# Edge-sort payload products in the rank stage: edge-major interleaved payload pieces, full-word column masks kept in PSUM, and half-group hand-offs between engines

A Trainium2 kernel in raw Bass, reviewed for correctness before it was run.

## The reference

~~~python
import numpy as np
import jax
import jax.numpy as jnp
def _softmax(x, axis=-1):
    return jax.nn.softmax(x, axis=axis)
def _gelu(x):
    return jax.nn.gelu(x, approximate=True)
def _silu(x):
    return jax.nn.silu(x)
def _sigmoid(x):
    return jax.nn.sigmoid(x)
def _layernorm(x, axis=-1, eps=1e-05):
    m = jnp.mean(x, axis=axis, keepdims=True)
    v = jnp.var(x, axis=axis, keepdims=True)
    return (x - m) / jnp.sqrt(v + eps)
def _scatter_add(tgt, idx, src, axis=0):
    return tgt.at[idx].add(src)
def _segment_sum(src, seg, n):
    return jax.ops.segment_sum(src, seg, n)
kernel_name = 'mk_gps_d1_gnn_r16_dc8996'
def setup_inputs(seed: int=0):
    np.random.seed(seed)
    _w = jnp.asarray
    def _rec_inputs():
        import jax
        import jax.numpy as jnp
        _gk = jax.random.key(seed)
        x = -0.0002117 + 1 * jax.random.normal(jax.random.fold_in(_gk, 1), (6250, 256), jnp.float32)
        src = jax.random.randint(jax.random.fold_in(_gk, 2), (100000,), 0, 6250, jnp.int32)
        dst = jax.random.randint(jax.random.fold_in(_gk, 3), (100000,), 0, 6250, jnp.int32)
        _o = jnp.argsort(dst, stable=True)
        src = src[_o]
        dst = dst[_o]
        edge_weight = jax.random.uniform(jax.random.fold_in(_gk, 12), (100000,), jnp.float32, 0.0, 1)
        return (x, src, dst, edge_weight)
    x, src, dst, edge_weight = _rec_inputs()
    def _L0_gnn_setup():
        import jax, jax.numpy as jnp
        import numpy as np
        N_NODES = 6250
        N_EDGES = 200000
        D_IN = 256
        D_OUT = 256
        key = jax.random.key(seed)
        k1, k2, k3, k4, k5, k6 = jax.random.split(key, 6)
        x = jax.random.normal(k1, (N_NODES, D_IN), dtype=jnp.float32)
        edge_row = jax.random.randint(k2, (N_EDGES,), 0, N_NODES, dtype=jnp.int32)
        edge_col = jax.random.randint(k3, (N_EDGES,), 0, N_NODES, dtype=jnp.int32)
        edge_val = jax.random.uniform(k4, (N_EDGES,), dtype=jnp.float32)
        bound = 1.0 / np.sqrt(D_IN)
        W = jax.random.uniform(k5, (D_OUT, D_IN), minval=-bound, maxval=bound, dtype=jnp.float32)
        b = jax.random.uniform(k6, (D_OUT,), minval=-bound, maxval=bound, dtype=jnp.float32)
        return {'x': x, 'edge_row': edge_row, 'edge_col': edge_col, 'edge_val': edge_val, 'W': W, 'b': b}
    _L0_gnn_all = _L0_gnn_setup()
    _L0_gnn_in = {k: v for k, v in _L0_gnn_all.items() if k in ('W', 'b')}
    del _L0_gnn_all
    def _L0_mix_setup():
        import jax, jax.numpy as jnp
        import numpy as np
        NUM_HEADS = 8
        key = jax.random.key(seed)
        ks = jax.random.split(key, 5)
        B, N, C = (8, 1024, 256)
        x = jax.random.normal(ks[0], (B, N, C), dtype=jnp.float32)
        Wq = jax.random.normal(ks[1], (C, C), dtype=jnp.float32) * 0.02
        Wkv = jax.random.normal(ks[2], (2 * C, C), dtype=jnp.float32) * 0.02
        Wproj = jax.random.normal(ks[3], (C, C), dtype=jnp.float32) * 0.02
        bproj = jnp.zeros((C,), dtype=jnp.float32)
        return {'x': x, 'Wq': Wq, 'Wkv': Wkv, 'Wproj': Wproj, 'bproj': bproj}
    _L0_mix_all = _L0_mix_setup()
    _L0_mix_in = {k: v for k, v in _L0_mix_all.items() if k in ('Wq', 'Wkv', 'Wproj', 'bproj')}
    del _L0_mix_all
    def _L0_ffn_setup():
        import jax, jax.numpy as jnp
        import numpy as np
        B, S, D, H, E, K = (8, 512, 256, 1024, 8, 2)
        key = jax.random.key(seed)
        ks = jax.random.split(key, 7)
        s_in = 1.0 / np.sqrt(D)
        s_hid = 1.0 / np.sqrt(H)
        return {'x': jax.random.normal(ks[0], (B, S, D), dtype=jnp.float32), 'Wg': jax.random.uniform(ks[1], (E, D), jnp.float32, -s_in, s_in), 'bg': jax.random.uniform(ks[2], (E,), jnp.float32, -s_in, s_in), 'W1': jax.random.uniform(ks[3], (E, H, D), jnp.float32, -s_in, s_in), 'b1': jax.random.uniform(ks[4], (E, H), jnp.float32, -s_in, s_in), 'W2': jax.random.uniform(ks[5], (E, D, H), jnp.float32, -s_hid, s_hid), 'b2': jax.random.uniform(ks[6], (E, D), jnp.float32, -s_hid, s_hid)}
    _L0_ffn_all = _L0_ffn_setup()
    _L0_ffn_in = {k: v for k, v in _L0_ffn_all.items() if k in ('Wg', 'bg', 'W1', 'b1', 'W2', 'b2')}
    del _L0_ffn_all
    return {'x': x, 'src': src, 'dst': dst, 'edge_weight': edge_weight, 'L0_gnn_W': _L0_gnn_in['W'], 'L0_gnn_b': _L0_gnn_in['b'], 'L0_mix_Wq': _L0_mix_in['Wq'], 'L0_mix_Wkv': _L0_mix_in['Wkv'], 'L0_mix_Wproj': _L0_mix_in['Wproj'], 'L0_mix_bproj': _L0_mix_in['bproj'], 'L0_ffn_Wg': _L0_ffn_in['Wg'], 'L0_ffn_bg': _L0_ffn_in['bg'], 'L0_ffn_W1': _L0_ffn_in['W1'], 'L0_ffn_b1': _L0_ffn_in['b1'], 'L0_ffn_W2': _L0_ffn_in['W2'], 'L0_ffn_b2': _L0_ffn_in['b2']}
def reference(x, src, dst, edge_weight, L0_gnn_W, L0_gnn_b, L0_mix_Wq, L0_mix_Wkv, L0_mix_Wproj, L0_mix_bproj, L0_ffn_Wg, L0_ffn_bg, L0_ffn_W1, L0_ffn_b1, L0_ffn_W2, L0_ffn_b2):
    import jax
    import jax.numpy as jnp
    def _L0_gnn_ref(x, edge_row, edge_col, edge_val, W, b):
        import jax, jax.numpy as jnp
        import numpy as np
        N_NODES = 6250
        N_EDGES = 200000
        D_IN = 256
        D_OUT = 256
        gathered = edge_val[:, None] * x[edge_col]
        agg = jax.ops.segment_sum(gathered, edge_row, num_segments=N_NODES)
        return jnp.einsum('nd,od->no', agg, W) + b
    def _L0_mix_ref(x, Wq, Wkv, Wproj, bproj):
        import jax, jax.numpy as jnp
        import numpy as np
        NUM_HEADS = 8
        B, N, C = x.shape
        h = NUM_HEADS
        d = C // h
        q = jnp.einsum('bnc,oc->bno', x, Wq).reshape(B, N, h, d).transpose(0, 2, 1, 3)
        kv = jnp.einsum('bnc,oc->bno', x, Wkv).reshape(B, N, 2, h, d)
        k = kv[:, :, 0].transpose(0, 2, 1, 3)
        v = kv[:, :, 1].transpose(0, 2, 1, 3)
        q = jax.nn.elu(q) + 1.0
        k = jax.nn.elu(k) + 1.0
        k_sum = k.sum(axis=2)
        D_inv = 1.0 / jnp.maximum(jnp.einsum('bhnd,bhd->bhn', q, k_sum), 1e-06)
        context = jnp.einsum('bhnd,bhne->bhde', k, v)
        attn = jnp.einsum('bhnd,bhde->bhne', q, context) * D_inv[..., None]
        out = attn.transpose(0, 2, 1, 3).reshape(B, N, C)
        out = jnp.einsum('bnc,oc->bno', out, Wproj) + bproj
        return out
    def _L0_ffn_ref(x, Wg, bg, W1, b1, W2, b2):
        import jax, jax.numpy as jnp
        import numpy as np
        B, S, D, H, E, K = (8, 512, 256, 1024, 8, 2)
        gate_scores = jnp.einsum('bsd,ed->bse', x, Wg) + bg
        topk_scores, topk_idx = jax.lax.top_k(gate_scores, K)
        topk_probs = jax.nn.softmax(topk_scores, axis=-1)
        combine = jnp.sum(topk_probs[..., None] * jax.nn.one_hot(topk_idx, E, dtype=x.dtype), axis=-2)
        out = jnp.zeros_like(x)
        for e in range(E):
            h = jax.nn.relu(jnp.einsum('bsd,hd->bsh', x, W1[e]) + b1[e])
            y = jnp.einsum('bsh,dh->bsd', h, W2[e]) + b2[e]
            out = out + combine[..., e:e + 1] * y
        return out
    xn = _layernorm(x, axis=-1)
    x = x + _L0_gnn_ref(xn, src, dst, edge_weight, L0_gnn_W, L0_gnn_b) + _L0_mix_ref(xn[None], L0_mix_Wq, L0_mix_Wkv, L0_mix_Wproj, L0_mix_bproj)[0]
    x = x + _L0_ffn_ref(_layernorm(x, axis=-1)[None], L0_ffn_Wg, L0_ffn_bg, L0_ffn_W1, L0_ffn_b1, L0_ffn_W2, L0_ffn_b2)[0]
    return x
_drawn_inputs = setup_inputs
def setup_inputs(seed=0):
    import zlib
    import numpy as np
    out = dict(_drawn_inputs(seed))
    spreads = {'L0_mix_bproj': (0.0, 0.1)}
    factors = {'L0_mix_Wq': 8.0,
     'L0_mix_Wkv': 8.0,
     'L0_mix_Wproj': 8.0,
     'L0_ffn_bg': 2.765,
     'L0_ffn_b1': 8.0,
     'L0_ffn_b2': 7.214}
    for name, (base, spread) in spreads.items():
        noise = np.random.default_rng([zlib.crc32(name.encode()), seed]).standard_normal(out[name].shape)
        drawn = base * np.exp(spread * noise) if base else spread * noise
        out[name] = jnp.asarray(drawn.astype(out[name].dtype))
    for name, factor in factors.items():
        out[name] = (out[name] * factor).astype(out[name].dtype)
    return out
~~~

## The kernel before

This version passed the check below.

Parts that the change does not touch are left out, as marked.

~~~python
import numpy as np
import concourse.bass as bass
from concourse import mybir
from contextlib import ExitStack
F32, F16, I32, U32, U16 = (mybir.dt.float32, mybir.dt.float16, mybir.dt.int32, mybir.dt.uint32, mybir.dt.uint16)
ALU = mybir.AluOpType
ACT = mybir.ActivationFunctionType
AX = mybir.AxisListType
P = 128
N, D = 6250, 256
NT = -(-N // P)
TAIL = N - (NT - 1) * P
NP = NT * P
BR = 2 * P
NB = -(-N // BR)
E = 100000
EF = E // P
ER = E - EF * P
GT, NG = 28, 28
EC = GT * NG
RUN, SC, PC = 8, 32, 4
KG, RPT = SC // RUN, P // RUN
AR = 4
RUNS = (E + NG // AR * NB * (RUN - 1)) // RUN
ETM = (RUNS + NB * (RPT - 1)) // RPT
UG, RB, HG, OG, BG, LEAD = 12, 8, 6, 5, 3, 5
GAIN = 6
ET = -(-ETM // (2 * UG)) * 2 * UG
assert EC > EF and GT * P + 2 * NB * (RUN - 1) <= SC * P and 4 * BR <= 2048 and NG % AR == 0
NE, H, TOP = 8, 1024, 2
MT = (TOP * N + NE * (P - 1)) // P
HB = H // P
DH = D // P
HEAD = 32
EPS = 1e-5
DEN_MIN = 1e-6
MISC = 3776
REC = 2440
CH = DH * NE * H // 1024
ROW = 2 * D + 2 * NE
# ... lines 41 to 73 left out
def build(nc, A, out):
    ctx = ExitStack()
    with ctx:
        c = Core()
        c.sem = nc.alloc_semaphore
        sb = lambda name, n, dt=F32: ctx.enter_context(nc.sbuf_tensor(name, [P, n], dt))
# ... lines 80 to 96 left out
        ps = ctx.enter_context(nc.psum_tensor("ps", [P, 8 * 512], F32))
# ... lines 98 to 104 left out
        dram = lambda name, shape, dt=F32: nc.dram_tensor(name, shape, dt).ap()
# ... lines 106 to 118 left out
def rank(nc, c, A):
    big, misc, rec = Arena(c.big, 32768), Arena(c.misc, MISC), Arena(c.rec, REC)
    rec.t = c.rec[:, :].bitcast(F32)
    hots = big.take(NB * EC, F16)
    onehot = matrix(hots, NB, EC)
    pick1 = matrix(big.take(NB * P, F16), NB, P)
    band = big.take(5 * P, F16)
    before_f, differ = big.take(P), big.take(P)
    mask_at = big.at
    mask, upto, base = (big.take(EC) for _ in range(3))
    place = c.pos[:, 0:EC].bitcast(F32)
    hi16, blk16 = (big.take(EC, F16) for _ in range(2))
    lo16 = blk16
    blk_at = big.at
    blk_i, low_i, high_i = (big.take(EC, I32) for _ in range(3))
    int1, int2, int3 = (a.bitcast(I32) for a in (mask, upto, base))
    KR = SC * P // RUN
    kio = big.take(KR, F16)
# ... lines 137 to 141 left out
    inreal, tiles_f, end = (big.take(2) for _ in range(3))
    tiles_i = big.take(2, I32)
    dd16 = matrix(big.take(2 * NG, F16), NG, 2)
    few = big.take(2, F16)
    zeros = big.take(P * PC // 2)
    ones_row = big.take(P)
    most2, clamp, s_f, both = (big.take(4) for _ in range(4))
    bits = big.take(2, I32)
    eps = big.take(2)
    lift = big.take(1)
    src_at = big.at
    src, dst, wgt = (big.take(EC, I32) for _ in range(3))
    pieces = big.take(PC * EC * 2, F16).rearrange("p (k n a) -> p k n a", k=PC, a=2)
    pairs = pieces.bitcast(I32)[:, :, :, 0]
    slot_no = matrix(big.take(P * GT, F16), P, GT)
    col_no = big.take(SC, F16)
    junk = [matrix(big.take(D), 1, D) for _ in range(4)]
    ring = Arena(c.big, 32768)
    slot_hot = [matrix(ring.take(P * GT, F16), P, GT) for _ in range(2)]
    col_hot = [matrix(ring.take(SC * GT, F16), GT, SC) for _ in range(2)]
    prod = [ring.take(PC * SC * GT, F16).rearrange("p (n k c) -> p n k c", k=PC, c=SC) for _ in range(2)]
    masks = [ring.take(SC * GT, U16) for _ in range(2)]
    assert ring.at <= NB * EC // 2
    TR = -(-ET // P)
    late = Arena(c.big, 32768)
    late.at = ring.at
    assert ring.at + TR * P * 2 <= NB * EC // 2 + NB * P // 2 and TR * P * 2 <= 3 * EC
    c.loaded = [matrix(at(0, TR * P * 2).bitcast(F16), TR, P * PC) for at in (
        lambda a, n: c.big[:, mask_at:mask_at + n], lambda a, n: c.big[:, blk_at:blk_at + n],
        lambda a, n: c.big[:, src_at:src_at + n], lambda a, n: late.take(n))]
    prod32 = [p.bitcast(I32) for p in prod]
    tile_no = rec.take(ET)
    started = rec.take(ET, F16)
    blk_row = rec.take(ET, I32)
    kconst, shifted = misc.take(NG * KG), misc.take(NG * KG)
    slot16, col16 = (misc.take(EC, F16) for _ in range(2))
    to = misc.take(NG * KG, I32)
    what = [misc.take(SC * PC, F16) for _ in range(4)]
    less, var, std, rstd, nbias = (misc.take(NT) for _ in range(5))
    wz = matrix(misc.take(DH * D), DH, D)
    xn = [misc.take(D) for _ in range(2)]
    zo = [misc.take(2 * D, F16) for _ in range(2)]
    xT = [matrix(misc.take(D), DH, P) for _ in range(2)]
    counts, row = c.wide[0], c.wide[1]
    prefix = [c.wide[u] for u in (1, 2, 0)]
    firsts, begins, diffs = c.bank[4][:, 0:NG], c.bank[4][:, 64:65], c.bank[4][:, 128:128 + NG]
    sort_ps = [c.bank[u][:, 0:PC * SC] for u in range(2)]
    tr_ps = [c.bank[4 + u][:, 0:D] for u in range(2)]
    z_ps = [c.bank[6 + u][:, 0:D] for u in range(2)]
    dest_at = matrix(c.bank[6][:, 0:2 * NG * KG], NG * KG, 2)
    Z = NT // (NG // 4)
    share = lambda i: range(i // 4 * Z + i % 4 * 2, i // 4 * Z + min(i % 4 * 2 + 2, Z))
    XC = 7
    HALF, EARLY = NT // 2, 26
    def passed(e, sem, m):
        if m >= 2:
            e.wait_ge(sem, m - 1)
    def stored(e, sems, m):
        if m >= 2:
            e.wait_ge(sems[m % 2], 16 * (m // 2))
    S = lambda name: c.sem("rank_" + name)
# ... lines 203 to 205 left out
    s_preset, s_x0, s_zero, s_g, s_c, s_k, s_cast = map(S, ("preset", "xzero", "zero", "gpsimd", "vector", "consts", "cast"))
    s_hot, s_cnt, s_runs, s_sta, s_end, s_row, s_blkrow, s_delta, s_diff, s_base = map(S, (
        "hot", "counts", "runs", "starts", "end", "row", "blkrow", "delta", "diff", "base"))
    s_pre, s_pos, s_ind, s_indg, s_dest, s_to, s_low, s_int, s_piece = map(S, (
        "prefix", "pos", "ind", "ind_gpsimd", "dest", "to", "low", "ints", "pieces"))
    s_std, s_norm, s_xn, s_tr, s_xt, s_z, s_zh, s_zo = map(S, ("std", "norm", "xn", "tr", "xt", "z", "zhigh", "zo"))
    s_max, s_mt, s_mr, s_mb, s_scale, s_whi, s_wlo = map(S, ("max", "most_t", "most_r", "most_b", "scale", "whigh", "wlow"))
    s_zs, s_xs = [S("zstore0"), S("zstore1")], [S("xstore0"), S("xstore1")]
    s_col, s_mask, s_hots, s_prod, s_sorted, s_what = map(S, ("colhot", "colmask", "slothot", "prod", "sorted", "what"))
    s_sc = [S(f"scatter{u}") for u in range(4)]
    cols = [(0, 512), (512, EC)]
    one = lambda a: a.rearrange("p (a t) -> p a t", a=1)
    twice = lambda a: a.rearrange("p (n a) -> p n a", a=1).to_broadcast([P, EC, 2])
    grouped = lambda a: matrix(a, NG, GT)
    areas = c.rec_d[0:AR * ET * RPT, :].rearrange("(a t s) w -> t a (s w)", a=AR, s=RPT)
    last = NT - 1
    ON_GPSIMD = [g for g in range(NG) if g % 7 in (1, 3, 5)]
    ON_VECTOR = [g for g in range(NG) if g not in ON_GPSIMD]
    reach_at = [2 + g * 22 // NG for g in range(NG)]
    with nc.Block(no_gpsimd_drain=True) as block:
        @block.sync
        def _(e):
            def edges_in(t, a, sem):
                e.dma_start(t[:, 0:EF], a[0:EF * P].rearrange("(p t) -> p t", p=P)).then_inc(sem, 16)
                if sem is s_src:
                    e.wait_ge(s_preset, 3)
                e.dma_start(t[0:ER, EF:EF + 1], a[EF * P:E].rearrange("(p t) -> p t", t=1)).then_inc(sem, 16)
            edges_in(src, A["src"], s_src)
            edges_in(wgt, A["edge_weight"].bitcast(I32), s_load)
            edges_in(dst, A["dst"], s_load)
            e.dma_start(wz, A["gnn_wT"]).then_inc(s_wz, 16)
# ... lines 237 to 244 left out
            for t in range(0, ET, P):
                k = min(P, ET - t)
                e.dma_start(areas[t:t + k], blank[0:k, :].rearrange("p (a w) -> p a w", a=1).to_broadcast(
                    [k, AR, P * PC])).then_inc(s_blank, 16)
            e.dma_start(c.z_d[0:P, :], blank).then_inc(s_blank, 16)
            e.wait_ge(s_blkrow, 1)
            e.dma_start(c.blk_d, blk_row[0:1, :]).then_inc(s_out, 16)
            def store(i):
# ... lines 253 to 274 left out
        def _(e):
# ... lines 276 to 319 left out
            def scatter(i):
                e.wait_ge(s_what, i + 1)
                for n in range(KG):
                    k = i * KG + n
# ... lines 324 to 331 left out
        def _(e):
            v = Chain(e, s_c)
            e.memset(src[:, EF:EC], NP + P).then_inc(s_preset, 1)
            e.memset(dst[:, EF:EC], 0).then_inc(s_preset, 1)
            e.memset(wgt[:, EF:EC], 0).then_inc(s_preset, 1)
            e.memset(c.acc[:, last * D:], 0.0).then_inc(s_x0, 1)
            e.memset(zeros, 0.0).then_inc(s_zero, 1)
# ... lines 339 to 354 left out
            e.wait_ge(s_load, 64)
            e.tensor_reduce(most2[:, 0:1], wgt.bitcast(F32), AX.X, ALU.max, apply_absolute_value=True).then_inc(s_max, 1)
            e.wait_ge(s_cnt, 1)
            v.link(e.tensor_tensor_scan(upto, mask, counts[:, 0:EC], 0.0, ALU.mult, ALU.add))
# ... lines 359 to 385 left out
            e.tensor_copy(c.before, before_f).then_inc(s_cast, 1)
            v.link(e.scalar_tensor_tensor(out=first_at, in0=first_run, scalar=float(RUN), in1=offset, op0=ALU.mult, op1=ALU.add))
            v.link(e.tensor_tensor(grouped(base), first_at.rearrange("p (g a) -> p g a", a=1).to_broadcast([P, NG, GT]),
                                   grouped(base), ALU.add))
            v.link(e.tensor_copy(hi16, base))
            v.add(e.tensor_tensor(lo16, base, hi16, ALU.subtract))
            e.wait_ge(s_diff, 1)
            v.link(e.tensor_copy(dd16[:, :, 0], diffs))
            v.add(e.tensor_tensor(dd16[:, :, 1], diffs, dd16[:, :, 0], ALU.subtract))
            v.sync()
            e.nop().then_inc(s_base, 1)
            def gains(n):
# ... lines 398 to 401 left out
                elif n == 1:
                    e.wait_ge(s_mt, 1)
                    v.link(e.tensor_reduce(clamp[0:2, 0:1], c.bank[7][0:2, 0:P], AX.X, ALU.max))
                    v.link(e.tensor_scalar(clamp[0:2, 0:1], clamp[0:2, 0:1], 2.0 ** -60, 2.0 ** 60, ALU.max, ALU.min))
                    v.link(e.tensor_scalar(bits[0:2, 0:1], clamp[0:2, 0:1].bitcast(I32), 0x7F800000, None, ALU.bitwise_and))
                    v.add(e.tensor_scalar(s_f[0:2, 0:1].bitcast(I32), bits[0:2, 0:1], -1.0, (254.0 + GAIN) * 2 ** 23, ALU.mult, ALU.add))
                    v.link(e.tensor_scalar(s_f[0:2, 1:2].bitcast(I32), bits[0:2, 0:1], GAIN * 2 ** 23, None, ALU.subtract))
                    v.add(e.tensor_scalar(both[0:2, 0:2], c.ident[0:2, 0:2], s_f[0:2, 0:1], None, ALU.mult))
                    e.tensor_scalar(both[0:2, 2:4], c.ident[0:2, 0:2], s_f[0:2, 1:2], None, ALU.mult).then_inc(s_mr, 1)
                else:
                    e.wait_ge(s_mb, 1)
                    v.add(e.tensor_copy(c.gscale, c.bank[7][:, 256:258]))
                    v.link(e.tensor_copy(both, c.bank[7][:, 256:260]))
                    e.tensor_tensor(c.gain, both[:, 2:3], both[:, 3:4], ALU.mult).then_inc(s_scale, 1)
            def moments(n):
                part = slice(0, HALF) if n == 0 else slice(HALF, NT)
                e.wait_ge(s_std, n + 1)
                v.link(e.reciprocal(rstd[:, part], std[:, part]))
                e.scalar_tensor_tensor(out=nbias[:, part], in0=less[:, part], scalar=16.0, in1=rstd[:, part],
                                       op0=ALU.mult, op1=ALU.mult).then_inc(s_norm, 1)
            def whole(n):
                if n == 0:
                    e.tensor_scalar(int3, dst, 3, None, ALU.bitwise_and).then_inc(s_low, 1)
                elif n == 1:
                    e.wait_ge(s_low, 1)
                    e.scalar_tensor_tensor(out=pieces[:, 1, :, :], in0=twice(int3), scalar=float(BR), in1=twice(low_i),
                                           op0=ALU.mult, op1=ALU.add).then_inc(s_int, 1)
                elif n == 2:
                    e.tensor_scalar(high_i, dst, 2, None, ALU.logical_shift_right).then_inc(s_int, 1)
                else:
                    e.wait_ge(s_whi, 1)
                    e.scalar_tensor_tensor(out=pieces[:, 3, :, :], in0=twice(wgt.bitcast(F32)), scalar=c.gscale[:, 0:1],
                                           in1=pieces[:, 2, :, :], op0=ALU.mult, op1=ALU.subtract).then_inc(s_wlo, 1)
            def indicate(n):
                k = ON_VECTOR.index(n)
                if k >= 2:
                    e.wait_ge(s_dest, ON_VECTOR[k - 2] + 1)
                e.tensor_scalar(ind_v[k % 2], kio, first_run[:, n:n + 1], None, ALU.is_ge).then_inc(s_ind, 1)
            e.wait_ge(s_g, 16)
            for b in range(NB):
                e.wait_ge(s_pre, b + 1)
                e.copy_predicated(place, onehot[:, b, :].bitcast(U16), prefix[b % 3][:, 0:EC]).then_inc(s_pos, 1)
                if b in (0, 2, 4):
                    gains(b // 2)
                if b in (5, 6, 7, 12):
# ... lines 447 to 452 left out
                e.wait_ge(s_pos, b + 1)
            v.link(e.tensor_copy(int1, place))
            v.add(e.tensor_scalar(blk_i, int1, 10, None, ALU.logical_shift_right))
            v.add(e.tensor_scalar(int2, int1, RUN - 1, None, ALU.bitwise_and))
            e.wait_ge(s_int, 1)
            v.link(e.tensor_scalar(int3, int1, 3, P - 1, ALU.logical_shift_right, ALU.bitwise_and))
            v.add(e.scalar_tensor_tensor(out=col16, in0=blk_i, scalar=float(RUN), in1=int2, op0=ALU.mult, op1=ALU.add))
            v.link(e.tensor_copy(slot16, int3))
            e.wait_ge(s_piece, 1)
            e.wait_ge(s_wlo, 1)
            def column(i):
                across = lambda a: a.rearrange("p (n a) -> p n a", a=1)
                e.tensor_tensor(col_hot[i % 2], one(col_no).to_broadcast([P, GT, SC]),
                                across(col16[:, i * GT:(i + 1) * GT]).to_broadcast([P, GT, SC]), ALU.is_equal).then_inc(s_col, 1)
            def hot(i):
                u = i % 2
                if i >= 2:
                    e.wait_ge(s_sorted, i - 1)
                edges = slice(i * GT, (i + 1) * GT)
                e.tensor_tensor(slot_hot[u], slot_no, one(slot16[:, edges]).to_broadcast([P, P, GT]), ALU.is_equal).then_inc(s_hots, 1)
                if i == 0:
                    e.wait_ge(s_dest, NG)
                    v.link(e.tensor_tensor(shifted, dest_at[:, :, 0], kconst, ALU.add))
                    e.tensor_tensor(to, dest_at[:, :, 1], shifted, ALU.add).then_inc(s_to, 1)
                if i == 8:
                    moments(1)
                e.wait_ge(s_mask, i + 1)
                e.tensor_tensor(prod32[u], masks[u].bitcast(I32).rearrange("p (n k c) -> p n k c", n=GT, k=1).to_broadcast([P, GT, PC, SC // 2]),
                                pairs[:, :, edges].rearrange("p k (n c) -> p n k c", c=1).to_broadcast([P, GT, PC, SC // 2]),
                                ALU.bitwise_and).then_inc(s_prod, 1)
                if i < NG - 1:
                    column(i + 1)
                for m in share(i):
                    e.wait_ge(s_zh, m + 1)
                    e.scalar_tensor_tensor(out=zo[m % 2][:, D:2 * D], in0=z_ps[m % 2], scalar=c.gscale[:, 1:2],
                                           in1=zo[m % 2][:, 0:D], op0=ALU.mult, op1=ALU.subtract).then_inc(s_zo, 1)
            column(0)
            for i in range(NG):
                hot(i)
        @block.scalar
        def _(e):
            e.wait_ge(s_k, 2)
            e.copy(pick1, c.ident[:, 0:NB].rearrange("p (t a) -> p t a", a=1).to_broadcast([P, NB, P])).then_inc(s_pick, 1)
            root = 1.0 / 16.0
            def total(t):
                if t >= 2:
                    e.wait_ge(s_sum, t - 1)
                e.activation(junk[t % 2], c.acc3[:, t:t + 1, :], ACT.Copy, scale=-root / D, accum_out=less[:, t:t + 1]).then_inc(s_sum, 1)
            def square(t):
                e.wait_ge(s_sum, t + 1)
                if t >= 2:
                    e.wait_ge(s_sq, t - 1)
                e.activation(junk[2 + t % 2], c.acc3[:, t:t + 1, :], ACT.Square, bias=less[:, t:t + 1], scale=root,
                             accum_out=var[:, t:t + 1]).then_inc(s_sq, 1)
            def deviation(n):
                part = slice(0, HALF) if n == 0 else slice(HALF, NT)
                e.wait_ge(s_sq, NT if n else HALF)
                e.activation(std[:, part], var[:, part], ACT.Sqrt, bias=eps[:, 0:1]).then_inc(s_std, 1)
            e.wait_ge(s_c, 2)
            for k in range(XC // 2 + 1):
                e.wait_ge(s_x[k], 16)
                n = range(k * XC, min(k * XC + XC, HALF))
                for t in n:
                    total(t)
                for t in n:
                    square(t)
            deviation(0)
            e.wait_ge(s_scale, 1)
            e.activation(pieces[:, 2, :, :], twice(wgt.bitcast(F32)), ACT.Copy, scale=c.gscale[:, 0:1]).then_inc(s_whi, 1)
            e.wait_ge(s_int, 2)
            e.activation(pieces[:, 0, :, :], twice(high_i), ACT.Identity, bias=lift[:, 0:1], scale=4.0).then_inc(s_piece, 1)
            def norm(m):
                if m in (0, HALF):
                    e.wait_ge(s_norm, 2 if m else 1)
                passed(e, s_tr, m)
                e.activation(xn[m % 2], c.acc3[:, m:m + 1, :], ACT.Identity, bias=nbias[:, m:m + 1],
                             scale=rstd[:, m:m + 1]).then_inc(s_xn, 1)
            def turned(m):
                e.wait_ge(s_tr, m + 1)
                passed(e, s_z, m)
                stored(e, s_xs, m)
                e.copy(xT[m % 2], matrix(tr_ps[m % 2], DH, P)).then_inc(s_xt, 1)
            def high(m):
                e.wait_ge(s_z, m + 1)
                stored(e, s_zs, m)
                e.activation(zo[m % 2][:, 0:D], z_ps[m % 2], ACT.Copy, scale=c.gscale[:, 1:2]).then_inc(s_zh, 1)
            rest = [(f, t) for k in range(XC // 2, XC) for f in (total, square) for t in range(max(HALF, k * XC), k * XC + XC)]
            e.wait_ge(s_x[XC - 1], 32)
            for k in range(XC // 2 + 1, XC - 1):
                e.wait_ge(s_x[k], 16)
            for f, t in rest[:EARLY]:
                f(t)
            for m in share(0):
                norm(m)
            def mask(i):
                e.wait_ge(s_col, i + 1)
                if i >= 2:
                    e.wait_ge(s_prod, i - 1)
                e.activation(matrix(masks[i % 2], GT, SC), col_hot[i % 2], ACT.Copy, scale=65535.0).then_inc(s_mask, 1)
            e.wait_ge(s_row, 1)
            e.activation(blk_row[0:1, :], row[0:1, 0:ET], ACT.Copy, scale=float(BR * D // P)).then_inc(s_blkrow, 1)
            mask(0)
            def evict(i):
                e.wait_ge(s_sorted, i + 1)
                if i >= 4:
                    e.wait_ge(s_sc[i % 4], 16 * KG * (i // 4))
                e.copy(what[i % 4].rearrange("p (c k) -> p c k", k=PC),
                       matrix(sort_ps[i % 2], PC, SC).rearrange("p k c -> p c k")).then_inc(s_what, 1)
            def sorting(i):
                for m in share(i):
                    turned(m)
                for m in share(i):
                    high(m)
                if i < NG - 1:
                    for m in share(i + 1):
                        norm(m)
                    mask(i + 1)
                for f, t in rest[EARLY + i * 6:EARLY + i * 6 + 6]:
                    f(t)
                evict(i)
# ... lines 573 to 577 left out
        def _(e):
# ... lines 579 to 631 left out
            for b in range(NB):
                places(b)
                if b == 1:
                    e.wait_ge(s_max, 2)
                    e.transpose(c.bank[7][0:2, 0:P], most2[:, 0:2], c.ident).then_inc(s_mt, 1)
                if b == 3:
                    e.wait_ge(s_mr, 1)
                    e.matmul(c.bank[7][:, 256:260], ones_row[0:2, :], both[0:2, :], start=True, stop=True).then_inc(s_mb, 1)
                for g in range(NG):
                    if reach_at[g] == b:
                        reach(g)
            e.wait_ge(s_pos, NB)
            e.wait_ge(s_started, 1)
            e.matmul(row[0:1, 0:512], few[:, 0:1], started[:, 0:512], start=True, stop=True)
            e.matmul(row[0:1, 512:ET], few[:, 0:1], started[:, 512:ET], start=True, stop=True).then_inc(s_row, 1)
            e.wait_ge(s_to, 1)
            def gather(i):
                u = i % 2
                e.wait_ge(s_prod, i + 1)
                e.wait_ge(s_hots, i + 1)
                if i >= 2:
                    e.wait_ge(s_what, i - 1)
                for n in range(GT):
                    l = e.matmul(matrix(sort_ps[u], PC, SC), slot_hot[u][:, :, n], prod[u][:, n, :, :],
                                 start=n == 0, stop=n == GT - 1)
                l.then_inc(s_sorted, 1)
            def sorting(i):
                for m in share(i):
                    turn(m)
                for m in share(i):
                    z(m)
                gather(i)
            for i in range(NG):
                sorting(i)
class Step:
    def __init__(self, j, u, more=True):
        self.j, self.u, self.more, self.i = j, u, more, j * 2 + u
# ... lines 669 to 676 left out
def paired(e, steps, body, chain=None, per=0):
# ... lines 678 to 687 left out
    body(Step(steps // 2, 0, False))
def edges(c):
    return matrix(c.rec[:, 0:2 * ET].bitcast(F16), ET, 4)
def collect(nc, c):
    misc = Arena(c.big, 32768)
    misc.at = 24576
    TR = -(-ET // P)
    q_i, dst_i = (misc.take(ET, I32) for _ in range(2))
    parts = [c.wide[k][:, 0:ET] for k in range(PC)]
    S = lambda name: c.sem("collect_" + name)
    s_blk, s_tr, s_v, s_q, s_w = map(S, ("blk", "tr", "vector", "q", "w"))
    marks = edges(c)
    with nc.Block(no_gpsimd_drain=True) as block:
# ... lines 701 to 714 left out
        def _(e):
            e.wait_ge(s_tr, 1)
            e.copy(q_i, parts[1]).then_inc(s_q, 1)
            for k in (2, 3):
                e.wait_ge(s_tr, k + 1)
                e.copy(marks[:, :, k], parts[k]).then_inc(s_w, 1)
        @block.vector
        def _(e):
# ... lines 723 to 732 left out
def graph(nc, c, A):
# ... lines 734 to 741 left out
    CW, CN = 512, 32
# ... lines 743 to 766 left out
    FB, AB, GAP = 4 * B0, NT + 6, 6
# ... lines 768 to 782 left out
    S = lambda name: c.sem("graph_" + name)
# ... lines 784 to 809 left out
    with nc.Block(no_gpsimd_drain=True) as block:
        @block.sync
        def _(e):
            e.dma_start(wk, A["kv_wT"][:, :, 0:D]).then_inc(s_w, 16)
            e.dma_start(wv, A["kv_wT"][:, :, D:2 * D]).then_inc(s_w, 16)
            e.dma_start(bias[0:1, :], A["proj_b"]).then_inc(s_w, 16)
            e.dma_start(bias[1:2, :], A["gnn_b"]).then_inc(s_w, 16)
            def block_of_x(s, u):
                e.dma_start(xT[u], c.xT_d[part_of(s * P, P), :].rearrange("p (h n) -> p h n", h=DH)).then_inc(s_x[u], 16)
# ... lines 819 to 874 left out
        def gather(e, q, u, tiles):
            for k in range(tiles):
# ... lines 877 to 881 left out
                e.indirect_dma_start(out=rows[n % RB], out_offset=None, in_=c.z_d,
                                     in_offset=bass.IndirectOffsetOnAxis(ap=idx[u][:, k:k + 1], axis=0)).then_inc(s_row[n % RB], 16)
        @block.gpsimd
        def _(e):
# ... lines 886 to 888 left out
        def _(e):
            def fetch(q):
                u = q % 3
                if q >= 3:
                    e.wait_ge(s_mm, (q - 2) * UG)
                e.copy(idx[u], marks.bitcast(U16)[:, part_of(q * UG, UG), 0]).then_inc(s_idx, 1)
                e.copy(near[u], marks[:, part_of(q * UG, UG), 1:4]).then_inc(s_near, 1)
            def weigh(j, t):
                n = j * (2 * UG) + t
                wait(e, s_same, n + 1)
                wait(e, s_mm, n - HG + 1)
                for half in range(2):
                    e.activation(hot[n % HG][:, half, :], same[n % OG], ACT.Copy,
                                 scale=near[n // UG % 3][:, t % UG, 1 + half:2 + half]).then_inc(s_hot, 1)
            def features(h, k, s):
                u = 1 - h % 2
                if k == 2 and live(s - 1):
                    e.wait_ge(s_k, s)
                    e.activation(turned[u], k_ps[u], ACT.Relu, scale=-1.0).then_inc(s_kr, 1)
                if k == 3 and live(s - 1):
                    e.wait_ge(s_kr, s)
                    wait(e, s_kf, s - 2)
                    e.activation(ex[u], turned[u], ACT.Exp, scale=-1.0).then_inc(s_ke, 1)
                if k == 4 and live(s - 1):
                    o = vo[(s - 1) % 3]
                    e.wait_ge(s_vz, s)
                    wait(e, s_ctx, s - 3)
                    if isinstance(s, int) and s == NT:
                        for m in range(DH):
                            e.copy(o[:, m, P:P + 1], c.valid).then_inc(s_vend, 1)
                        e.activation(o[:, :, 0:P], matrix(v_ps[u], DH, P), ACT.Copy, scale=c.valid).then_inc(s_vo, 1)
                    else:
                        e.copy(o[:, :, 0:P], matrix(v_ps[u], DH, P)).then_inc(s_vo, 1)
            def attention(h, k, b):
                u = 1 - h % 2
                flat_q = lambda a: a.rearrange("p a b -> p (a b)")
                if k == 2 and live(b - 1):
                    e.wait_ge(s_q, b)
                    e.activation(turned[u], flat_q(q_ps[u]), ACT.Relu, scale=-1.0).then_inc(s_qr, 1)
                if k == 3 and live(b - 1):
                    e.wait_ge(s_qr, b)
                    if isinstance(b, int) and b <= 2:
                        e.wait_ge(s_kf, NT)
                    else:
                        e.wait_ge(s_qf, b - 2)
                    e.activation(ex[u], turned[u], ACT.Exp, scale=-1.0).then_inc(s_qe, 1)
                if k == 5 and live(b - 5):
                    e.wait_ge(s_tr, b - 4)
                    wait(e, s_pj, b - 6)
                    e.copy(aT[(b - 5) % 2], matrix(tr_ps, DH, P)).then_inc(s_aT, 1)
            def weights(layer, m):
                if layer == 0 and m == 0:
# ... lines 941 to 948 left out
                e.activation(weight(layer, 0, m), unsplit(layer, m), ACT.Copy,
                             scale=c.scale[:, layer:layer + 1]).then_inc(s_hi, 1)
            def turn(j, at):
                for t in range(tiles_of(at)):
# ... lines 953 to 975 left out
        def _(e):
# ... lines 977 to 1062 left out
            def weights(layer, m):
                e.wait_ge(s_hi, m + 1 + CN * layer)
                e.scalar_tensor_tensor(out=weight(layer, 1, m), in0=unsplit(layer, m), scalar=c.scale[:, layer:layer + 1],
                                       in1=weight(layer, 0, m), op0=ALU.mult, op1=ALU.subtract).then_inc(s_lo, 1)
            def turn(j, at):
                _, starts = nc.values_load_multi_w_load_instructions(
# ... lines 1069 to 1107 left out
        def _(e):
# ... lines 1109 to 1170 left out
            def product(j, t):
                n = j * 2 * UG + t
                e.wait_ge(s_hot, 2 * (n + 1))
                e.wait_ge(s_row[n % RB], 16 * (n // RB + 1))
                wait(e, s_add, n - BG + 1)
                w, z = hot[n % HG], rows[n % RB]
# ... lines 1177 to 1193 left out
            e.wait_ge(s_w, 16 * 4)
            e.matmul(bias_ps, ones[0:2, :], bias[0:2, :], start=True, stop=True).then_inc(s_bias, 1)
            e.matmul(ctx_ps, zeros[:, 0:P], matrix(zeros[:, 0:DH * (P + 1)], DH, P + 1), start=True, stop=False)
            for at in range(LOOPS):
                turn(at, at)
def route(nc, c, A):
# ... lines 1200 to 1214 left out
    XB, TB, GB, LIFT = 3, 6, 7, 2048.0
# ... lines 1216 to 1221 left out
    S = lambda name: c.sem("route_" + name)
# ... lines 1223 to 1231 left out
    with nc.Block(no_gpsimd_drain=True) as block:
# ... lines 1233 to 1242 left out
        def _(e):
# ... lines 1244 to 1269 left out
            def norm(i):
                if i >= XB:
                    e.wait_ge(s_lo, i - XB + 1)
                e.tensor_scalar(xn[i % XB], c.acc3[:, i:i + 1, :], mean[:, i:i + 1], rstd[:, i:i + 1],
                                ALU.subtract, ALU.mult).then_inc(s_xn, 1)
            def score(g):
                e.wait_ge(s_gate, g * GB + GB)
# ... lines 1277 to 1281 left out
            AHEAD, MORE = 10, 4
# ... lines 1283 to 1310 left out
        def _(e):
# ... lines 1312 to 1317 left out
            for i in range(NT):
                e.wait_ge(s_hi, i + 1)
                e.tensor_tensor(tok[i % TB][:, D:2 * D], xn[i % XB], tok[i % TB][:, 0:D], ALU.subtract).then_inc(s_lo, 1)
        @block.scalar
        def _(e):
# ... lines 1323 to 1329 left out
            def high(i):
                e.wait_ge(s_xn, i + 1)
                if i >= TB:
                    e.wait_ge(s_st[i % TB], 16 * (i // TB))
                    e.wait_ge(s_tr, i - TB + 1)
                e.copy(tok[i % TB][:, 0:D], xn[i % XB]).then_inc(s_hi, 1)
            def turned_copy(i):
                e.wait_ge(s_tr, i + 1)
                if i >= 2:
                    e.wait_ge(s_gate, i - 1)
                e.copy(xT[i % 2], tr_ps[i % 2]).then_inc(s_xt, 1)
            EARLY = 4
            e.wait_ge(s_w, 32)
            e.copy(wg16[:, :, 0:NE], wg).then_inc(s_wh, 1)
            deviation(0)
            for i in range(NT + 2):
# ... lines 1346 to 1409 left out
    with nc.Block(no_gpsimd_drain=True) as block:
# ... lines 1411 to 1419 left out
        def _(e):
# ... lines 1421 to 1428 left out
            for k in range(TOP):
# ... lines 1430 to 1434 left out
                if k == 0:
                    v.link(e.scalar_tensor_tensor(out=scores, in0=hot[0], scalar=-3e38, in1=scores, op0=ALU.mult, op1=ALU.add))
            e.tensor_tensor(gap, best[1], best[0], ALU.subtract).then_inc(s_gap, 1)
            for k in range(TOP):
                v.add(e.tensor_scalar(hot[k][:, NT - 1, :], hot[k][:, NT - 1, :], c.valid, None, ALU.mult))
            v.sync()
            e.tensor_tensor(turned(mask16), hot[0], hot[1], ALU.add).then_inc(s_mask, 1)
            e.wait_ge(s_ex, 1)
            v.link(e.tensor_scalar(total, ex, 1.0, None, ALU.add))
# ... lines 1444 to 1476 left out
        def _(e):
            e.wait_ge(s_mask, 1)
            e.wait_ge(s_c, 1)
            e.matmul(flat(above), c.before, flat(mask16), start=True, stop=True)
            e.matmul(flat(sums), ones16, flat(mask16), start=True, stop=True).then_inc(s_cnt, 1)
    GR = NT // GB
# ... lines 1483 to 1489 left out
    MW = MT + MT % 2
# ... lines 1491 to 1561 left out
def experts(nc, c, A):
# ... lines 1563 to 1574 left out
    S = lambda name: c.sem("experts_" + name)
    s_b, s_bias, s_bx, s_tr, s_xt, s_h, s_relu, s_high, s_low, s_out, s_y2, s_y = map(S, (
        "b1", "bias", "b1_x", "tr", "xt", "h", "relu", "high", "low", "out", "y2", "y"))
    AHEAD, LAG = 6, HB + HB // 2
# ... lines 1579 to 1584 left out
    KNOWN = 8
# ... lines 1586 to 1598 left out
    def first(e, i, x, m):
# ... lines 1600 to 1602 left out
        if i >= 2 and m % half == 0:
            e.wait_ge(s_relu, 2 * i - 3 + m // half)
        o = h_ps[u][:, m, :]
        for h in range(DH):
# ... lines 1607 to 1612 left out
    def second(e, i, x, m):
        u = i % 2
        if m % half == 0:
            e.wait_ge(s_low, 2 * i + 1 + m // half)
        if m == 0 and i >= 2:
            e.wait_ge(s_t, i - 1)
# ... lines 1619 to 1626 left out
    def relu(e, i, x):
        u = i % 2
        e.wait_ge(s_p, i + 1)
        if i >= 4:
            e.wait_ge(s_y, i - 3)
        e.copy(weight[i % 4], shares[u][:, bass.ds(x, 1)]).then_inc(s_wt, 1)
        e.copy(b1x[u], b1[:, bass.ds(x * HB, HB)]).then_inc(s_bx, 1)
        e.wait_ge(s_bx, i + 1)
        for n in range(2):
# ... lines 1636 to 1641 left out
    def result(e, i):
        u = i % 2
        e.wait_ge(s_t, i + 1)
        if i >= 2:
            e.wait_ge(s_ys[u], 16 * (i // 2))
        e.activation(y[u], y2[u], ACT.Copy, scale=weight[i % 4]).then_inc(s_y, 1)
    def total(e, i, x):
        u = i % 2
# ... lines 1650 to 1657 left out
    with nc.Block(no_gpsimd_drain=True) as block:
        @block.sync
        def _(e):
            e.dma_start(b1, A["b1T"]).then_inc(s_b, 16)
            e.dma_start(b2, A["b2"].rearrange("(a e) d -> a (e d)", a=1).to_broadcast([P, NE * D])).then_inc(s_b2, 16)
            e.wait_ge(s_b2, 16)
        @block.gpsimd
# ... lines 1665 to 1687 left out
        def _(e):
            e.wait_ge(s_b, 16)
            e.activation(b1, b1, ACT.Copy, scale=c.scale[:, 0:1]).then_inc(s_bias, 1)
            e.wait_ge(s_bias, 1)
            def step(i):
                u = i % 2
                e.wait_ge(s_tr, i + 1)
                if i >= 2:
                    e.wait_ge(s_h, 2 * i - 2)
                e.copy(xT[u], tr_ps[u]).then_inc(s_xt, 1)
                e.copy(shares[u], xs[u][:, 2 * D:ROW].bitcast(F32)).then_inc(s_p, 1)
            for i in range(MT + 1):
                if i < MT:
# ... lines 1701 to 1710 left out
        def _(e):
            def split(i, n):
# ... lines 1713 to 1718 left out
                e.wait_ge(s_high, 2 * i + 1 + n)
                e.tensor_tensor(low[u][:, part, :], hidden[:, part, :], high[u][:, part, :], ALU.subtract).then_inc(s_low, 1)
            e.wait_ge(s_b2, 16)
            for i in range(MT + 2):
# ... lines 1723 to 1746 left out
_INS = ["x", "src", "dst", "edge_weight", "gnn_wT", "gnn_b", "q_wT", "kv_wT", "proj_wT", "proj_b",
        "gate_wT", "gate_b", "w1T", "b1T", "w2T", "b2"]
def kernel(**inputs):
# ... lines 1750 to 1766 left out
    for name in _INS:
        arrays["in_" + name] = _np.ascontiguousarray(lay[name])
        args[name] = nc.dram_tensor("in_" + name, lay[name].shape, _mybir.dt.from_np(lay[name].dtype),
                                    kind="ExternalInput").ap()
    out = nc.dram_tensor("out0", (N, D), F32, kind="ExternalOutput").ap()
# ... lines 1772 to 1774 left out
~~~

## The change

The four fp16 payload pieces of an edge are stored side by side, so that two pieces form one 32-bit word and the doubled copies disappear. ScalarE turns the column one-hot into an int32 mask of 0 or -1, placed in PSUM banks 2 and 3. VectorE ANDs that mask with the payload words to build the moving operand of the sorting matmuls. The column numbers are also copied to PSUM, so that neither the one-hot compare nor the AND reads two SBUF tensors. Each group is handed over in two halves of 14 edge columns, so that mask, product and matmul overlap.

~~~diff
--- before.py
+++ after.py
@@ -150,27 +150,27 @@
     eps = big.take(2)
     lift = big.take(1)
     src_at = big.at
     src, dst, wgt = (big.take(EC, I32) for _ in range(3))
-    pieces = big.take(PC * EC * 2, F16).rearrange("p (k n a) -> p k n a", k=PC, a=2)
-    pairs = pieces.bitcast(I32)[:, :, :, 0]
+    payload = big.take(PC * EC, F16)
+    pieces = matrix(payload, EC, PC)
+    pairs = matrix(payload.bitcast(I32), EC, PC // 2)
     slot_no = matrix(big.take(P * GT, F16), P, GT)
     col_no = big.take(SC, F16)
     junk = [matrix(big.take(D), 1, D) for _ in range(4)]
     ring = Arena(c.big, 32768)
     slot_hot = [matrix(ring.take(P * GT, F16), P, GT) for _ in range(2)]
     col_hot = [matrix(ring.take(SC * GT, F16), GT, SC) for _ in range(2)]
-    prod = [ring.take(PC * SC * GT, F16).rearrange("p (n k c) -> p n k c", k=PC, c=SC) for _ in range(2)]
-    masks = [ring.take(SC * GT, U16) for _ in range(2)]
+    prod = [matrix(ring.take(PC * SC * GT, F16), GT, PC * SC) for _ in range(2)]
     assert ring.at <= NB * EC // 2
     TR = -(-ET // P)
     late = Arena(c.big, 32768)
     late.at = ring.at
     assert ring.at + TR * P * 2 <= NB * EC // 2 + NB * P // 2 and TR * P * 2 <= 3 * EC
     c.loaded = [matrix(at(0, TR * P * 2).bitcast(F16), TR, P * PC) for at in (
         lambda a, n: c.big[:, mask_at:mask_at + n], lambda a, n: c.big[:, blk_at:blk_at + n],
         lambda a, n: c.big[:, src_at:src_at + n], lambda a, n: late.take(n))]
-    prod32 = [p.bitcast(I32) for p in prod]
+    prod32 = [p.bitcast(I32).rearrange("p n (k c) -> p n k c", c=SC) for p in prod]
     tile_no = rec.take(ET)
     started = rec.take(ET, F16)
     blk_row = rec.take(ET, I32)
     kconst, shifted = misc.take(NG * KG), misc.take(NG * KG)
@@ -185,8 +185,11 @@
     counts, row = c.wide[0], c.wide[1]
     prefix = [c.wide[u] for u in (1, 2, 0)]
     firsts, begins, diffs = c.bank[4][:, 0:NG], c.bank[4][:, 64:65], c.bank[4][:, 128:128 + NG]
     sort_ps = [c.bank[u][:, 0:PC * SC] for u in range(2)]
+    HT = GT // 2
+    col_row = c.bank[3][:, 480:480 + SC]
+    masks = [matrix(c.bank[2 + h][:, 0:HT * SC].bitcast(I32), HT, SC) for h in range(2)]
     tr_ps = [c.bank[4 + u][:, 0:D] for u in range(2)]
     z_ps = [c.bank[6 + u][:, 0:D] for u in range(2)]
     dest_at = matrix(c.bank[6][:, 0:2 * NG * KG], NG * KG, 2)
     Z = NT // (NG // 4)
@@ -214,9 +217,8 @@
     s_col, s_mask, s_hots, s_prod, s_sorted, s_what = map(S, ("colhot", "colmask", "slothot", "prod", "sorted", "what"))
     s_sc = [S(f"scatter{u}") for u in range(4)]
     cols = [(0, 512), (512, EC)]
     one = lambda a: a.rearrange("p (a t) -> p a t", a=1)
-    twice = lambda a: a.rearrange("p (n a) -> p n a", a=1).to_broadcast([P, EC, 2])
     grouped = lambda a: matrix(a, NG, GT)
     areas = c.rec_d[0:AR * ET * RPT, :].rearrange("(a t s) w -> t a (s w)", a=AR, s=RPT)
     last = NT - 1
     ON_GPSIMD = [g for g in range(NG) if g % 7 in (1, 3, 5)]
@@ -423,16 +425,16 @@
                 if n == 0:
                     e.tensor_scalar(int3, dst, 3, None, ALU.bitwise_and).then_inc(s_low, 1)
                 elif n == 1:
                     e.wait_ge(s_low, 1)
-                    e.scalar_tensor_tensor(out=pieces[:, 1, :, :], in0=twice(int3), scalar=float(BR), in1=twice(low_i),
+                    e.scalar_tensor_tensor(out=pieces[:, :, 1], in0=int3, scalar=float(BR), in1=low_i,
                                            op0=ALU.mult, op1=ALU.add).then_inc(s_int, 1)
                 elif n == 2:
                     e.tensor_scalar(high_i, dst, 2, None, ALU.logical_shift_right).then_inc(s_int, 1)
                 else:
                     e.wait_ge(s_whi, 1)
-                    e.scalar_tensor_tensor(out=pieces[:, 3, :, :], in0=twice(wgt.bitcast(F32)), scalar=c.gscale[:, 0:1],
-                                           in1=pieces[:, 2, :, :], op0=ALU.mult, op1=ALU.subtract).then_inc(s_wlo, 1)
+                    e.scalar_tensor_tensor(out=pieces[:, :, 3], in0=wgt.bitcast(F32), scalar=c.gscale[:, 0:1],
+                                           in1=pieces[:, :, 2], op0=ALU.mult, op1=ALU.subtract).then_inc(s_wlo, 1)
             def indicate(n):
                 k = ON_VECTOR.index(n)
                 if k >= 2:
                     e.wait_ge(s_dest, ON_VECTOR[k - 2] + 1)
@@ -461,9 +463,9 @@
             e.wait_ge(s_piece, 1)
             e.wait_ge(s_wlo, 1)
             def column(i):
                 across = lambda a: a.rearrange("p (n a) -> p n a", a=1)
-                e.tensor_tensor(col_hot[i % 2], one(col_no).to_broadcast([P, GT, SC]),
+                e.tensor_tensor(col_hot[i % 2], one(col_row).to_broadcast([P, GT, SC]),
                                 across(col16[:, i * GT:(i + 1) * GT]).to_broadcast([P, GT, SC]), ALU.is_equal).then_inc(s_col, 1)
             def hot(i):
                 u = i % 2
                 if i >= 2:
@@ -475,18 +477,23 @@
                     v.link(e.tensor_tensor(shifted, dest_at[:, :, 0], kconst, ALU.add))
                     e.tensor_tensor(to, dest_at[:, :, 1], shifted, ALU.add).then_inc(s_to, 1)
                 if i == 8:
                     moments(1)
-                e.wait_ge(s_mask, i + 1)
-                e.tensor_tensor(prod32[u], masks[u].bitcast(I32).rearrange("p (n k c) -> p n k c", n=GT, k=1).to_broadcast([P, GT, PC, SC // 2]),
-                                pairs[:, :, edges].rearrange("p k (n c) -> p n k c", c=1).to_broadcast([P, GT, PC, SC // 2]),
-                                ALU.bitwise_and).then_inc(s_prod, 1)
+                for h in range(2):
+                    e.wait_ge(s_mask, 2 * i + h + 1)
+                    half = slice(i * GT + h * HT, i * GT + (h + 1) * HT)
+                    e.tensor_tensor(prod32[u][:, h * HT:(h + 1) * HT, :, :],
+                                    masks[h].rearrange("p n (k c) -> p n k c", k=1).to_broadcast([P, HT, PC // 2, SC]),
+                                    pairs[:, half, :].rearrange("p n (k c) -> p n k c", c=1).to_broadcast([P, HT, PC // 2, SC]),
+                                    ALU.bitwise_and).then_inc(s_prod, 1)
                 if i < NG - 1:
                     column(i + 1)
                 for m in share(i):
                     e.wait_ge(s_zh, m + 1)
                     e.scalar_tensor_tensor(out=zo[m % 2][:, D:2 * D], in0=z_ps[m % 2], scalar=c.gscale[:, 1:2],
                                            in1=zo[m % 2][:, 0:D], op0=ALU.mult, op1=ALU.subtract).then_inc(s_zo, 1)
+            e.wait_ge(s_row, 1)
+            v.link(e.tensor_copy(col_row, col_no))
             column(0)
             for i in range(NG):
                 hot(i)
         @block.scalar
@@ -517,11 +524,11 @@
                 for t in n:
                     square(t)
             deviation(0)
             e.wait_ge(s_scale, 1)
-            e.activation(pieces[:, 2, :, :], twice(wgt.bitcast(F32)), ACT.Copy, scale=c.gscale[:, 0:1]).then_inc(s_whi, 1)
+            e.activation(pieces[:, :, 2], wgt.bitcast(F32), ACT.Copy, scale=c.gscale[:, 0:1]).then_inc(s_whi, 1)
             e.wait_ge(s_int, 2)
-            e.activation(pieces[:, 0, :, :], twice(high_i), ACT.Identity, bias=lift[:, 0:1], scale=4.0).then_inc(s_piece, 1)
+            e.activation(pieces[:, :, 0], high_i, ACT.Identity, bias=lift[:, 0:1], scale=4.0).then_inc(s_piece, 1)
             def norm(m):
                 if m in (0, HALF):
                     e.wait_ge(s_norm, 2 if m else 1)
                 passed(e, s_tr, m)
@@ -545,20 +552,22 @@
             for m in share(0):
                 norm(m)
             def mask(i):
                 e.wait_ge(s_col, i + 1)
-                if i >= 2:
-                    e.wait_ge(s_prod, i - 1)
-                e.activation(matrix(masks[i % 2], GT, SC), col_hot[i % 2], ACT.Copy, scale=65535.0).then_inc(s_mask, 1)
+                for h in range(2):
+                    if i >= 1:
+                        e.wait_ge(s_prod, 2 * i + h - 1)
+                    e.activation(masks[h], col_hot[i % 2][:, h * HT:(h + 1) * HT, :], ACT.Copy, scale=-1.0).then_inc(s_mask, 1)
             e.wait_ge(s_row, 1)
             e.activation(blk_row[0:1, :], row[0:1, 0:ET], ACT.Copy, scale=float(BR * D // P)).then_inc(s_blkrow, 1)
+            e.wait_ge(s_blkrow, 1)
             mask(0)
             def evict(i):
                 e.wait_ge(s_sorted, i + 1)
                 if i >= 4:
                     e.wait_ge(s_sc[i % 4], 16 * KG * (i // 4))
-                e.copy(what[i % 4].rearrange("p (c k) -> p c k", k=PC),
-                       matrix(sort_ps[i % 2], PC, SC).rearrange("p k c -> p c k")).then_inc(s_what, 1)
+                e.copy(what[i % 4].rearrange("p (c k a) -> p c k a", k=PC // 2, a=2),
+                       sort_ps[i % 2].rearrange("p (k c a) -> p c k a", k=PC // 2, a=2)).then_inc(s_what, 1)
             def sorting(i):
                 for m in share(i):
                     turned(m)
                 for m in share(i):
@@ -646,15 +655,15 @@
             e.matmul(row[0:1, 512:ET], few[:, 0:1], started[:, 512:ET], start=True, stop=True).then_inc(s_row, 1)
             e.wait_ge(s_to, 1)
             def gather(i):
                 u = i % 2
-                e.wait_ge(s_prod, i + 1)
                 e.wait_ge(s_hots, i + 1)
                 if i >= 2:
                     e.wait_ge(s_what, i - 1)
                 for n in range(GT):
-                    l = e.matmul(matrix(sort_ps[u], PC, SC), slot_hot[u][:, :, n], prod[u][:, n, :, :],
-                                 start=n == 0, stop=n == GT - 1)
+                    if n % HT == 0:
+                        e.wait_ge(s_prod, 2 * i + n // HT + 1)
+                    l = e.matmul(sort_ps[u], slot_hot[u][:, :, n], prod[u][:, n, :], start=n == 0, stop=n == GT - 1)
                 l.then_inc(s_sorted, 1)
             def sorting(i):
                 for m in share(i):
                     turn(m)
~~~

## The check

The check is the build for the chip, then a run in the instruction-level simulator with its race detector on. The run must end, and the outputs must be finite and agree with the reference within bounds. The ways it can end:

A. it passes
B. a data race: two accesses to the same memory (SBUF, PSUM or DRAM) that nothing orders, a PSUM bank conflict among them
C. a semaphore race: a wait that different increments can meet, or an increment or clear that is not ordered with a wait and can change what the wait sees
D. deadlock or hang: instructions wait on each other for ever, whether the build finds the cycle, the simulator stops, or the run times out
E. NaN or inf turns up in an output or on the way
F. wrong values: finite, but they differ from the reference by more than the check allows
G. a read of memory that was never written or still holds another tile's data, or an access out of bounds
H. the build refuses the kernel: no space, an operand or instruction that the hardware rules do not allow, or a check of the builder such as low-precision accumulation
I. the chip stops the program with an error

## The review, before the run

**Layout.** `pairs[n, j]` holds pieces 2j and 2j+1. `prod32[n, k, c]` is mask[n, c] AND pairs[n, k], so each fp16 row of `prod` is ordered (k, c, a). `evict` reads `sort_ps` as `(k c a)` and writes `what` as `(c k a)`, which puts piece 2k+a at the place it had before. Safe.

**Mask values.** `scale=-1.0` gives -1 (all ones) or -0.0, which becomes integer 0. The output is 4 bytes wide, as Scalar's PSUM writes need. The AND has int32 on all three operands and only one PSUM input. Safe.

**Pieces.** Vector and Scalar now write interleaved 2-byte columns, for example `pieces[:, :, 1]` beside `pieces[:, :, 2]`, with no order between them. The bytes are disjoint. `collect` already has Scalar writing strided columns `marks[:, :, k]`. The reader waits on `s_piece`, `s_wlo` and `s_int`.

**Counts.**
- `s_mask` and `s_prod` rise by two per group, 56 in all.
- The product waits `2*i + h + 1`.
- The mask waits `2*i + h - 1`, which is the same half of group i-1.
- `gather` waits `2*i + 1` at n=0 and `2*i + 2` at n=14.

All agree.

**Reuse.**
- `col_hot[(i+1) % 2]` is rewritten after `s_mask` 2i+2, so mask(i-1) has finished.
- `prod[u]` is guarded by `s_sorted` i-1.
- `col_row` is written under `v.link` before column(0) reads it.

**Space.** The ring is 3584+896+3584 = 8064 words, so `late` ends at 9856, below 11400. The payload shrinks from 3136 to 1568 words.

**Deadlock.** Vector now waits for `s_row` before hot(0). PE signals it ahead of its own `s_to` wait, after `s_pos` NB and `s_started`. The producer of `s_started` is not shown. Unless it depends on `s_to`, there is no cycle.

**PSUM banks.** The use of `c.wide` in `prefix`, `collect` and `rank` implies two banks each. `row = c.wide[1]` is then banks 2 and 3, and `row[0:1, 512:ET]` with ET=816 occupies bank 3, columns 0 to 303. `masks[0]` is bank 2, `masks[1]` is bank 3, and `col_row` is bank 3, columns 480 to 511.

In the steady state the banks are ordered:
- column(i+1) reads bank 3 after both halves of mask(i).
- mask(i+1) waits for `s_col` i+2.
- Each half of the mask waits for the earlier product to finish reading its bank.

PE touches only banks 0, 1 and 4 to 7 in this phase.

The entry to the phase is different. Scalar runs `e.wait_ge(s_row, 1)` and then `e.activation(blk_row[0:1, :], row[0:1, 0:ET], ...)`, which reads bank 3 on partition 0. Vector also runs only `e.wait_ge(s_row, 1)`, then `v.link(e.tensor_copy(col_row, col_no))`, which writes bank 3 on all 128 partitions. column(0) then reads that bank.

The new `e.wait_ge(s_blkrow, 1)` stands on Scalar before mask(0). It protects `row` from the masks and does nothing for Vector. No semaphore runs from the `blk_row` read to Vector before `s_mask`, and none runs the other way. The bytes are disjoint, but the bank and quadrant are the same. The Trainium skill's PSUM page says that two engines in one bank and quadrant at once raise a collision even at different columns.

In time the Vector copy probably comes later. About six 784-column operations, roughly 3 to 4 µs, follow the last `s_pos`, while PE and the 816-element read need about 2 µs. A checker that goes by overlap in time might therefore see nothing. One that goes by ordering reports it. Waiting for `s_blkrow` on Vector would close the gap.

**Least trust:** the `col_row` copy against Scalar's read of `row` in bank 3.

Chances: A 0.34, B 0.53, C 0.02, D 0.03, E 0.01, F 0.02, G 0.02, H 0.03, I 0.00.

Forecast: B.

## The result

The version failed with a data race.

~~~text
PsumBankConflict: PSUM bank conflict (core 0): DVE WRITE(ps) and the earlier Activation READ(ps) both use PSUM bank 3, partitions 0-31, and nothing orders them: the earlier instruction is Activation instruction #81 and engine DVE is only synchronized with Activation instructions through #52. Two engines may not access one 2048-byte PSUM bank within the same 32-partition quadrant at the same time, reads included and whether or not their bytes overlap (here partitions 0-0 on Activation and 0-127 on DVE): the bank is one single-ported RAM per partition and the hardware does not arbitrate. On trn2 the NEFF runs to completion and NRT reports TRAINIUM_NC_ERROR_TYPE_PSUM_COLLISION (NRT_EXEC_COMPLETED_WITH_ERR, code 1004), a colliding read can return corrupted data and a colliding Activation or DVE write is mostly dropped; measured for every pairing of a PE write, an Activation read or write and a DVE read or write in one block, clean across quadrants and across banks. Order the two with a semaphore wait, or put them on different banks. (neuron-cc's scheduler fences such pairs, in a pass concourse does not run; Tile serializes the accesses to each PSUM bank.)
Prior Instruction I-1476 : ACT Activation wait:S[rank_row]>=1 out=[dt.int32@rec_set+1224:[[2440, 1], [1, 816]]] in=[dt.float32@ps_set+1024:[[4096, 1], [1, 816]], 0, 512, 0] func=ActivationFunctionType.Copy  update:S[rank_blkrow]++1
Current Instruction I-973 : DVE TensorCopy wait:S[rank_row]>=1 out=[dt.float32@ps_set+2016:[[4096, 128], [1, 32]]] in=[dt.float16@big_set+50936:[[65536, 128], [1, 32]]]  update:S[rank_vector]++1
~~~

## The repair

A later version passed the same check. Against the failing version:

~~~diff
--- before.py
+++ after.py
@@ -485,19 +485,19 @@
                                     masks[h].rearrange("p n (k c) -> p n k c", k=1).to_broadcast([P, HT, PC // 2, SC]),
                                     pairs[:, half, :].rearrange("p n (k c) -> p n k c", c=1).to_broadcast([P, HT, PC // 2, SC]),
                                     ALU.bitwise_and).then_inc(s_prod, 1)
                 if i < NG - 1:
                     column(i + 1)
                 for m in share(i):
                     e.wait_ge(s_zh, m + 1)
                     e.scalar_tensor_tensor(out=zo[m % 2][:, D:2 * D], in0=z_ps[m % 2], scalar=c.gscale[:, 1:2],
                                            in1=zo[m % 2][:, 0:D], op0=ALU.mult, op1=ALU.subtract).then_inc(s_zo, 1)
-            e.wait_ge(s_row, 1)
+            e.wait_ge(s_blkrow, 1)
             v.link(e.tensor_copy(col_row, col_no))
             column(0)
             for i in range(NG):
                 hot(i)
         @block.scalar
         def _(e):
             e.wait_ge(s_k, 2)
             e.copy(pick1, c.ident[:, 0:NB].rearrange("p (t a) -> p t a", a=1).to_broadcast([P, NB, P])).then_inc(s_pick, 1)
             root = 1.0 / 16.0
~~~

## Why

**Where the bytes lie.** The tool places Scalar's read at `ps_set+1024`, 816 columns of partition 0, which is elements 1024 to 1839. A bank is 512 fp32 elements, so bank 3 is elements 1536 to 2047. The second part of the read, columns 512 to 815 of `row`, therefore lies in bank 3 at columns 0 to 303.

Vector's write is at `ps_set+2016`, 32 columns on 128 partitions. That is columns 480 to 511 of bank 3, as `col_row = c.bank[3][:, 480:480 + SC]` says. No byte is shared. What is shared is bank 3 in partitions 0 to 31.

**Why nothing orders them.** PE signals `s_row` once the two `row` matmuls are done. Two engines then start from that one signal:

- Scalar: `e.wait_ge(s_row, 1)`, then `e.activation(blk_row[0:1, :], row[0:1, 0:ET], ...)`, which reads banks 2 and 3.
- Vector: `e.wait_ge(s_row, 1)`, then `v.link(e.tensor_copy(col_row, col_no))`, which writes bank 3.

`s_row` orders each of them after PE. It says nothing about one against the other.

The last shown wait of Vector on Scalar's work before the copy is `e.wait_ge(s_piece, 1)`. After the activation that signals `s_piece`, Scalar issues `rest[:EARLY]` (26 activations), the norms of `share(0)` (Z = 49 // 7 = 7, so m = 0 and 1) and then the `blk_row` read. If only activations are numbered, 52 + 26 + 2 + 1 = 81. That agrees with "Activation instruction #81" and "through #52". The numbering rule itself is not shown.

The failing version does add `e.wait_ge(s_blkrow, 1)`, but on Scalar, before `mask(0)`. It keeps the masks off `row` until it has been read. It does not hold Vector.

The kernel before had no such pair. `column` read `col_no` from SBUF and the masks were in SBUF, so in the lines shown Vector had no reason to touch bank 3 at this point.

**The repair.** It has one line: Vector waits for `s_blkrow` instead of `s_row`. `s_blkrow` is raised by the very activation that reads `row`, so the copy starts after that read has finished. The wait on `s_row` is not lost, because Scalar passed it before it issued the read.

This is a cure and not a silenced check: the two accesses now have an order. Later uses of the bank follow from it. `column(0)` comes after the linked copy, and `mask(0)` waits for `s_col`. The semaphore has one increment and several waits for 1, so no count changes.

The rest of the change stands as it was: interleaved pieces, half groups, doubled counts of `s_mask` and `s_prod`, the new order in `evict`. The later version passes with all of it, so none of it caused this failure. With the repair, Scalar's own wait on `s_blkrow` seems to be covered through `s_col` as well; leaving it out was not run.

The evidence does not settle whether the two accesses would overlap in time.

## On a chip

It can do harm on a chip: the Trainium skill's PSUM page reports that a ScalarE read and a VectorE write in one bank and quadrant at the same time raise a collision error even at disjoint columns, and that a colliding read mostly gets wrong data. The tool's message calls a colliding write mostly dropped, but the page adds that a write colliding only with a read landed intact. Here a collision could spoil `blk_row`, and also the compare in `column(0)`, whose read of bank 3 nothing orders against Scalar's read either. Whether the two would really meet in time is not shown, since the tool reports only a missing order.

## The review in hindsight

The review forecast the right letter and named the exact pair. The deciding step was to count `row[0:1, 512:ET]` into bank 3 beside `col_row`, and then to ask which semaphore runs between Scalar and Vector instead of stopping at the wait both of them share. It also saw that the new wait on `s_blkrow` "does nothing for Vector", and that Vector's waiting for it "would close the gap"; the repair does exactly that.

One step is weak. "In time the Vector copy probably comes later" starts the clock at the last `s_pos` and takes Scalar to be standing at `s_row` already. Between the `s_piece` activation and the `blk_row` read Scalar issues 26 activations of `rest` and two norms, which the estimate does not count; the lines shown do not settle whether they are done by the last `s_pos`. That estimate, with the thought that a checker might go by overlap in time, left 0.34 on a pass. The tool's words "nothing orders them" show that it goes by ordering, so the missing semaphore was enough.

## What to carry to other kernels

When a buffer is moved into PSUM, list every other access to that bank in the same phase, disjoint columns and a single partition included, and find the semaphore that orders each pair of engines. Two engines that wait for the same producer are ordered after it, but that wait does not order them with each other. If one of them reads the bank and the other is about to write it, the writer should wait for the semaphore that the read itself raises, or for one that is raised only after that read has finished.
